# A change to a kernel

A Trainium2 kernel in raw Bass. Each change is traced through the code before it is run; then its result is given, and at the end why.

## The inputs

From the reference program:

~~~python
kernel_name = 'mk_conv_seq_d1_conv_nchw16_5d5294'
~~~

The reference program's inputs, by name, type and shape:

~~~text
x: float32 [16, 16, 197, 768]
L0_conv_down_w: float32 [192, 768]
L0_conv_down_b: float32 [192]
L0_conv_ldw_w: float32 [192, 1, 3, 3]
L0_conv_lpw_w: float32 [192, 192]
L0_conv_lnorm_g: float32 [192]
L0_conv_lnorm_b: float32 [192]
L0_conv_tdw_w: float32 [192, 1, 3]
L0_conv_tpw_w: float32 [192, 192]
L0_conv_tmlp_w1: float32 [384, 192]
L0_conv_tmlp_b1: float32 [384]
L0_conv_tmlp_w2: float32 [192, 384]
L0_conv_tmlp_b2: float32 [192]
L0_conv_tnorm_g: float32 [192]
L0_conv_tnorm_b: float32 [192]
L0_conv_attn_in_w: float32 [576, 192]
L0_conv_attn_in_b: float32 [576]
L0_conv_attn_out_w: float32 [192, 192]
L0_conv_attn_out_b: float32 [192]
L0_conv_aproj_w: float32 [192, 192]
L0_conv_aproj_b: float32 [192]
L0_conv_anorm_g: float32 [192]
L0_conv_anorm_b: float32 [192]
L0_conv_gate_w1: float32 [192, 384]
L0_conv_gate_b1: float32 [192]
L0_conv_gate_w2: float32 [576, 192]
L0_conv_gate_b2: float32 [576]
L0_conv_up_w: float32 [768, 192]
L0_conv_up_b: float32 [768]
L0_conv_cls_w: float32 [768, 192]
L0_conv_cls_b: float32 [768]
~~~

## The kernel

This version passes the check below. Parts that the changes do not touch are left out, as marked.

~~~python
from contextlib import ExitStack
import concourse.bass as bass
from concourse import mybir
F32 = mybir.dt.float32
U32 = mybir.dt.uint32
ACT = mybir.ActivationFunctionType
ALU = mybir.AluOpType
AX = mybir.AxisListType
B, T, SIDE, C, A = 16, 16, 14, 768, 192
HW = SIDE * SIDE
PT = 2 * HW
HA = A // 2
KC = C // 128
PAIRS = T // 2
NPAIR = B * PAIRS
HID = 2 * A
KH = HID // 128
TOPK, HEADS = 8, 4
# ... lines 19 to 49 left out
def after(engine, clip, step):
    steps = CHAIN[engine]
    return clip * len(steps) + (steps.index(step) + 1)
def build(nc, xp, xcls, wdown, w96, wsetup, wcls, w2, aout, v96, v48, v128, consts, out, outcls):
    ds = bass.ds
    with ExitStack() as ctx:
        def sb(name, shape, dt=F32):
            return ctx.enter_context(nc.sbuf_tensor(name, shape, dt))
        def sem(name):
            return ctx.enter_context(nc.semaphore(name))
# ... lines 60 to 66 left out
        VP = sb("VP", [128, KH + 2 * KC])
# ... lines 68 to 86 left out
        NRM = sb("NRM", [HA, 4, PAIRS, PT])
# ... lines 88 to 96 left out
        RY = sb("RY", [HA, 2, PT])
        RT = sb("RT", [HA, 2, PT])
        FT = sb("FT", [HA, 2, PT])
        FU = sb("FU", [HA, 2, 2, PT])
        FS = sb("FS", [HA, 2, B * T])
# ... lines 102 to 105 left out
        G = sb("G", [HA, 2, 2, NANC])
# ... lines 107 to 110 left out
        S = sb("S", [NANC, HEADS, NANC])
# ... lines 112 to 125 left out
        GG = sb("GG", [HA, 6])
        GB = sb("GB", [HA, 6])
        GC = sb("GC", [HA, 2])
# ... lines 129 to 140 left out
        delta_ready = sem("delta_ready")
# ... lines 142 to 146 left out
        gathered = sem("gathered")
# ... lines 148 to 154 left out
        sq_summed = sem("sq_summed")
        w1_done = sem("w1_done")
# ... lines 157 to 160 left out
        rs_first = sem("rs_first")
        rs_square = sem("rs_square")
        newton_a = sem("newton_a")
# ... lines 164 to 172 stand in the diff
        chain_act = sem("chain_act")
        chain_dve = sem("chain_dve")
        cls_loaded = sem("cls_loaded")
        cls_mean = sem("cls_mean")
# ... lines 177 to 181 left out
        def hold(eng, semaphore, value):
            eng.wait_ge(semaphore, value)
            eng.sem_inc(holds, 1)
# ... lines 185 to 199 left out
        def _(sp):
            for h in range(2):
                sp.sem_inc(stored[h], 16)
            for dst, src in ((WD[:], wdown), (W[:], w96), (XC[0:HA].rearrange("p k n -> p (k n)")[:, 0:NSETUP], wsetup),
                             (W2[:], w2), (AOUT[:], aout), (VA[:], v96), (VH[:], v48), (VP[:], v128),
                             (CST[:], consts)):
                sp.dma_start(dst, src).then_inc(wts_loaded, 16)
            def load_xa(s):
                for h in range(2):
                    sp.wait_ge(xa_used, 2 * s + (h + 1))
                    sp.dma_start(XA[:, HK * h:HK * h + HK, :], xp[s, :, HK * h:HK * h + HK, :]).then_inc(xa_loaded[h], 16)
            def load_xc(k):
                for h in range(2):
                    sp.wait_ge(stored[h], 16 * k + 16)
                    sp.dma_start(XC[:, HK * h:HK * h + HK, :], xp[k, :, HK * h:HK * h + HK, :]).then_inc(xc_loaded[h], 16)
            def store(k):
                for h in range(2):
                    sp.wait_ge(resid, KC * k + (HK * (h + 1) + 2))
                    sp.dma_start(out[k, :, HK * h:HK * h + HK, :], XC[:, HK * h:HK * h + HK, :]).then_inc(stored[h], 16)
            AHEAD = PAIRS + 2
            for s in range(AHEAD):
# ... lines 221 to 233 stand in the diff
                sp.wait_ge(stored[h], 16 * NPAIR + 16)
            sp.dma_start(XC[0:HA].rearrange("p k n -> p (k n)")[:, 0:2 * C], wcls).then_inc(cls_loaded, 16)
            sp.wait_ge(cls_out, KC)
            sp.dma_start(outcls, XA[:].rearrange("p k n -> p (k n)")[:, 0:KC * B * T]).then_inc(cls_stored, 16)
            sp.wait_ge(cls_stored, 16)
        @block.tensor
        def _(pe):
# ... lines 241 to 254 left out
            pe.sem_inc(xa_used, 2)
            for done in (w1_done, w2_done, stats_done):
                pe.sem_inc(done, 1)
            pe.wait_ge(setup_act, 1)
            pe.wait_ge(setup_dve, 7)
            def down_start(s):
                pe.wait_ge(h_ready, KH * s)
            def down_blocks(s, blocks):
                for k in blocks:
                    if k % HK == 0:
                        pe.wait_ge(xa_loaded[k // HK], 16 * s + 16)
                    for m in range(2):
                        mm = nc.tensor.matmul(PS[0:HA, m, 0:PT], WD[:, k, HA * m:HA * m + HA], XA[:, k, :],
                                              start=(k == 0), stop=(k == KC - 1))
                    if k % HK == HK - 1:
                        mm.then_inc(xa_used, 1)
            def down(s):
                down_start(s)
                down_blocks(s, range(KC))
            def local(s):
                pe.wait_ge(conv_gelu, 2 * s + 2)
                pe.wait_ge(trans_out, 2 * s + 1)
                for m in range(2):
                    for h in range(2):
                        mm = nc.tensor.matmul(PS[0:HA, 2 + m, 0:PT], LPW[:, h, HA * m:HA * m + HA], GL[:, h, :],
                                              start=(h == 0), stop=(h == 1))
                mm.then_inc(lpw_done, 1)
            def salience(s):
                pe.wait_ge(abs_summed, s + 1)
                pe.wait_ge(newton_a, s)
                nc.tensor.matmul(PS[0:1, 7, 0:PT], ONES[:, 0:1], ADS[:], start=True, stop=True).then_inc(sal_ready, 1)
            def hidden(s, blocks=range(KH), with_a=True):
# ... lines 287 to 291 left out
                for m in blocks:
# ... lines 293 to 295 left out
                    mm.then_inc(w1_done, 1)
            def transition(s):
                pe.wait_ge(local_out, s + 1)
                for k in range(KH):
                    pe.wait_ge(h_ready, KH * s + (KH + k + 1))
                    for m in range(2):
                        mm = nc.tensor.matmul(PS[0:HA, 2 + m, 0:PT], W2[:, k, HA * m:HA * m + HA], H1[:, k, :],
                                              start=(k == 0), stop=(k == KH - 1))
                mm.then_inc(w2_done, 1)
            def stats(s, with_a=True):
                for n in range(2):
                    pe.wait_ge(sq_summed, 2 * s + (n + 2))
                    if n and with_a:
                        pe.wait_ge(topk_step, 5 * s + 10)
                    mm = nc.tensor.matmul(PS[0:HA, 6 + n, 0:PT], ONES[:, 0:HA], SQS[:, n, :], start=True, stop=True)
                mm.then_inc(stats_done, 1)
            def up_block(k, m):
                pe.wait_ge(resid, KC * k + (m + 1))
                for h in range(2):
# ... lines 315 to 328 stand in the diff
                        col = part * A + hd * DH
                        for h in range(2):
                            mm = nc.tensor.matmul(PS[0:DH, 4 + part, hd * NANC:(hd + 1) * NANC], AIN[:, h, col:col + DH],
                                                  TOK[:, h, :], start=(h == 0), stop=(h == 1))
                mm.then_inc(chain_pe, 1)
            def values(c):
                pe.wait_ge(chain_dve, after("dve", c, "q"))
# ... lines 336 to 338 left out
            def scores(c):
                pe.wait_ge(chain_dve, after("dve", c, "k"))
# ... lines 341 to 343 left out
            def turn(c):
                pe.wait_ge(chain_act, after("act", c, "v"))
                pe.wait_ge(chain_dve, after("dve", c, "prob"))
# ... lines 347 to 349 left out
            def mix(c):
                pe.wait_ge(chain_dve, after("dve", c, "turned"))
# ... lines 352 to 355 left out
            def attn_out(c):
                pe.wait_ge(chain_dve, after("dve", c, "mixed"))
# ... lines 358 to 362 left out
            def anchors(c):
                pe.wait_ge(chain_dve, after("dve", c, "out"))
# ... lines 365 to 369 left out
            def mean_gate1(c):
                pe.wait_ge(chain_dve, after("dve", c, "ap_scaled"))
# ... lines 372 to 378 left out
            def anchor_var(c):
                pe.wait_ge(chain_act, after("act", c, "square"))
# ... lines 381 to 383 left out
            def gate2(c):
                pe.wait_ge(chain_act, after("act", c, "gelu"))
                for q in range(6):
                    for h in range(2):
# ... lines 388 to 453 stand in the diff
            pe.wait_ge(cls_mean, 1)
            WC = XC[0:HA].rearrange("p k n -> p (k n)")[:, 0:2 * C].rearrange("p (h n) -> p h n", h=2)
            for m in range(KC):
                pe.wait_ge(resid, KC * NPAIR + 2)
                if m >= 2:
                    pe.wait_ge(cls_out, m - 1)
                for h in range(2):
                    mm = nc.tensor.matmul(PS[:, 4 + m % 2, 0:B * T], WC[:, h, 128 * m:128 * m + 128], FS[:, h, :],
# ... lines 462 to 464 left out
        def _(act):
            act.sem_inc(h_ready, KH)
            act.sem_inc(trans_out, 1)
            act.wait_ge(setup_pe, 2)
            act.wait_ge(consts_set, 4)
            nc.scalar.activation(W1P[:], PS[0:HA, 0:2, 0:HID], ACT.Identity).then_inc(setup_act, 1)
# ... lines 471 to 477 stand in the diff
                                         PS[0:HA, h, 0:PT].rearrange("p (f r c) -> p f r c", f=2, c=SIDE),
                                         ACT.Identity, bias=vec("down_b")[:, h:h + 1]).then_inc(ph_ready, 1)
            def take_abs(s, b, j):
                act.wait_ge(delta_ready, 2 * s + 2)
                hold(act, abs_summed, s)
                for h in range(2):
                    nc.scalar.activation(AD[:, h, :], DL[:, h, ds(2 * j + 1, 2), :].rearrange("p f n -> p (f n)"), ACT.Abs,
                                         accum_out=DPS[:, h, b & 1, ds(j, 1)]).then_inc(abs_ready, 1)
            def take_local(s, j):
                act.wait_ge(lpw_done, s + 1)
                hold(act, fused, s + 1)
                nc.scalar.activation(NRM[:, 0:2, j, :], halves(2), ACT.Identity).then_inc(local_out, 1)
# ... lines 490 to 498 stand in the diff
                    nc.scalar.activation(H1[:, m, :], PS[:, (0, 1, 6)[m], 0:PT], ACT.Gelu,
                                         bias=VP[:, m:m + 1]).then_inc(h_ready, 1)
            def take_transition(s, j):
                hold(act, w2_done, s + 2)
                for h in range(2):
                    nc.scalar.activation(NRM[:, 2 + h, j, :], PS[0:HA, 2 + h, 0:PT], ACT.Identity,
                                         bias=vec("mlp_b2")[:, h:h + 1]).then_inc(trans_out, 1)
                act.wait_ge(trans_out, 2 * s + 3)
                hold(act, sq_summed, 2 * s + 2)
                nc.scalar.activation(SQ[:], NRM[:, 2:4, j, :], ACT.Square).then_inc(sq_ready, 1)
            def conv_gelus(s):
                act.wait_ge(conv_taps, 18 * s + 18)
                act.wait_ge(lpw_done, s)
                for h in range(2):
                    nc.scalar.activation(GL[:, h, :].rearrange("p (f r c) -> p f r c", f=2, c=SIDE),
                                         window(CV, h, 0), ACT.Gelu).then_inc(conv_gelu, 1)
# ... lines 515 to 523 stand in the diff
            def attn_exp(c):
                act.wait_ge(chain_dve, after("dve", c, "shifted"))
                nc.scalar.activation(S[:], S[:], ACT.Exp).then_inc(chain_act, 1)
            def anchor_squares(c):
                act.wait_ge(chain_dve, after("dve", c, "centred"))
                nc.scalar.activation(ASQ[:], XCN[:], ACT.Square).then_inc(chain_act, 1)
            def gate_gelu(c):
                act.wait_ge(chain_dve, after("dve", c, "gate1"))
                nc.scalar.activation(GH[:], GH[:], ACT.Gelu).then_inc(chain_act, 1)
            def gate_exp(c):
                act.wait_ge(chain_dve, after("dve", c, "gshift"))
                nc.scalar.activation(GT[:], GT[:], ACT.Exp).then_inc(chain_act, 1)
            def anchor_rsqrt(c):
                act.wait_ge(chain_pe, after("pe", c, "var"))
# ... lines 538 to 602 stand in the diff
                pool.wait_ge(abs_ready, 2 * s + 2)
                pool.wait_ge(sal_ready, s)
                nc.gpsimd.tensor_tensor(ADS[:], AD[:, 0, :], AD[:, 1, :], ALU.add).then_inc(abs_summed, 1)
            def sum_squares(s, n):
                pool.wait_ge(sq_ready, 2 * s + (n + 1))
                pool.wait_ge(stats_done, s + 1)
                nc.gpsimd.tensor_tensor(SQS[:, n, :], SQ[:, 0, :], SQ[:, 1, :], ALU.add).then_inc(sq_summed, 1)
# ... lines 610 to 614 left out
            def gather(s, b, j):
                pool.wait_ge(topk_step, 5 * s + 5)
                for f, frame in tokens(s):
                    for r, token in enumerate(frame):
                        last = nc.gpsimd.tensor_copy(G[:, b & 1, :, ds((2 * j + f) * TOPK + r, 1)],
                                                     PD[:, s & 1, :, ds(token + f * HW, 1)])
                last.then_inc(gathered, 1)
            def scatter(k, j):
                pool.wait_ge(fused, k + (PAIRS + 1))
                for f, frame in tokens(k):
                    for r, token in enumerate(frame):
# ... lines 626 to 654 stand in the diff
        def _(dve):
            v = nc.vector
            dve.sem_inc(newton_a, 1)
# ... lines 658 to 663 stand in the diff
            dve.wait_ge(consts_set, 4)
            dve.wait_ge(wts_loaded, 16 * (WEIGHT_LOADS - 1))
            v.tensor_reduce(WM[0:HA, 0:2], LPW, AX.X, ALU.add)
            v.tensor_reduce(WM[:, 2:2 + KH], W2[:], AX.X, ALU.add).then_inc(setup_dve, 1)
            dve.wait_ge(setup_dve, 1)
            v.tensor_scalar(WM[:, 2:2 + KH], WM[:, 2:2 + KH], 1.0 / A, None, ALU.mult).then_inc(setup_dve, 1)
            v.tensor_scalar(WM[0:HA, 0:2], WM[0:HA, 0:2], 1.0 / A, None, ALU.mult).then_inc(setup_dve, 1)
# ... lines 671 to 676 left out
            v.tensor_tensor(vec("mlp_b2"), vec("mlp_b2"), PS[0:HA, 2, 0:1].to_broadcast([HA, 2]), ALU.subtract).then_inc(setup_dve, 1)
            def delta(s, b, j):
                dve.wait_ge(ph_ready, 2 * s + 2)
                here = ph_base(j & 1)
                before = here if isinstance(j, int) and j == 0 else ph_base(1 - (j & 1)) + FP
                for f, prev in ((0, before), (1, here)):
                    v.tensor_tensor(DL[:, :, ds(2 * j + 1 + f, 1), :].rearrange("p h f (r c) -> p h (f r) c", c=SIDE),
                                    frame2(PH, here + f * FP), frame2(PH, prev), ALU.subtract).then_inc(delta_ready, 1)
            def anchor_source(s, j):
                dve.wait_ge(gathered, s)
                for f in range(2):
                    dve.wait_ge(delta_ready, 2 * s + (f + 1))
                    v.tensor_tensor(PD[:, s & 1, :, f * HW:(f + 1) * HW].rearrange("p h (r c) -> p h r c", c=SIDE),
# ... lines 690 to 699 stand in the diff
                            tap = v.tensor_scalar(TV[:, h, :], src, TDW[:, h, 0:1], None, ALU.mult)
                        else:
                            dve.wait_ge(tconv_taps, 6 * s + (2 * k + h - 1))
                            tap = v.scalar_tensor_tensor(out=TV[:, h, :], in0=src, scalar=TDW[:, h, k:k + 1],
                                                         in1=TV[:, h, :], op0=ALU.mult, op1=ALU.add)
                        tap.then_inc(tconv_taps, 1)
            def conv_taps_of(s, j, first, last):
                for step in range(first, last):
                    k, h = step // 2, step % 2
                    src = rows(PH, h, ph_base(j & 1) + (k // 3 - 1) * PITCH + (k % 3 - 1))
                    dst = rows(CV, h, 0)
                    if k == 0:
                        if h == 0:
                            dve.wait_ge(conv_gelu, 2 * s)
                        tap = v.tensor_scalar(dst, src, LDW[:, h, 0:1], None, ALU.mult)
                    else:
                        dve.wait_ge(conv_taps, 18 * s + (step - 1))
                        tap = v.scalar_tensor_tensor(out=dst, in0=src, scalar=LDW[:, h, k:k + 1], in1=dst,
                                                     op0=ALU.mult, op1=ALU.add)
# ... lines 719 to 725 stand in the diff
                    dve.wait_ge(xc_loaded[m // HK], 16 * k + 16)
                v.scalar_tensor_tensor(out=XC[:, m, :], in0=PS[:, 4 + m % 2, 0:PT], scalar=VP[:, KH + m:KH + m + 1],
                                       in1=XC[:, m, :], op0=ALU.add, op1=ALU.add).then_inc(resid, 1)
            def topk(s):
                hold(dve, sal_ready, s + 1)
# ... lines 731 to 733 left out
                for f in range(2):
                    sal = PS[0:1, 7, f * HW:(f + 1) * HW]
                    hold(dve, topk_step, 5 * s + 2)
                    v.max_index(IDN[:, f * TOPK:(f + 1) * TOPK], MX[:, f, :], sal).then_inc(topk_step, 1)
                dve.wait_ge(topk_step, 5 * s + 4)
# ... lines 739 to 766 stand in the diff
            def clip_delta(c):
                link(v.tensor_reduce(GIN[:, 0:2], DPS[:, :, c & 1, :], AX.X, ALU.add), c, "dp")
                link(v.tensor_scalar(GIN[:, 0:2], GIN[:, 0:2], 1.0 / (T * HW), None, ALU.mult), c, "dp_scaled")
                dve.wait_ge(gathered, PAIRS * c + (PAIRS + 1))
                link(v.tensor_copy(TOK[:], G[:, c & 1, :, :]), c, "tok")
            def take_heads(c):
                dve.wait_ge(chain_pe, after("pe", c, "qk"))
                for part, dst, step in ((0, QH, "q"), (1, KHD, "k")):
                    link(v.tensor_tensor(dst[:], PS[0:DH, 4 + part, 0:HEADS * NANC].rearrange("p (h n) -> p h n", h=HEADS),
                                         VH[:, part, :].unsqueeze(2).to_broadcast([DH, HEADS, NANC]), ALU.add), c, step)
            def softmax_top(c):
                dve.wait_ge(chain_pe, after("pe", c, "scores"))
# ... lines 779 to 785 left out
            def softmax_end(c):
                dve.wait_ge(chain_act, after("act", c, "exp"))
# ... lines 788 to 791 left out
            def take_turned(c):
                dve.wait_ge(chain_pe, after("pe", c, "turned"))
                link(v.tensor_copy(ST[:], PS[:, 4, 0:HEADS * NANC].rearrange("p (h n) -> p h n", h=HEADS)), c, "turned")
            def take_mixed(c):
                dve.wait_ge(chain_pe, after("pe", c, "mixed"))
                link(v.tensor_tensor(OH[:], PS[0:DH, 5, 0:HEADS * NANC].rearrange("p (h n) -> p h n", h=HEADS),
                                     VH[:, 2, :].unsqueeze(2).to_broadcast([DH, HEADS, NANC]), ALU.add), c, "mixed")
            def take_projected(c, bank, dst, bias, step):
                dve.wait_ge(chain_pe, after("pe", c, step))
# ... lines 801 to 806 left out
            def centre(c):
                dve.wait_ge(chain_pe, after("pe", c, "mean_gate1"))
                link(v.tensor_tensor(XCN[:], A2[:], PS[0:HA, 4, 0:NANC].unsqueeze(1).to_broadcast([HA, 2, NANC]),
                                     ALU.subtract), c, "centred")
                link(v.tensor_tensor(GH[:], vec("gate_b1"), PS[0:HA, 4, 256:258], ALU.add), c, "gate1")
            three = [HA, 3, 2]
            g3 = GT[:].rearrange("p (g h) -> p g h", h=2)
            def gates_top(c):
                dve.wait_ge(chain_pe, after("pe", c, "gate2"))
                link(v.tensor_tensor(GT[:], vec("gate_b2"), PS[0:HA, 4, 300:306], ALU.add), c, "gate2")
                link(v.tensor_tensor(GM[:], GT[:, 0:2], GT[:, 2:4], ALU.max), c, "gmax1")
                link(v.tensor_tensor(GM[:], GM[:], GT[:, 4:6], ALU.max), c, "gmax2")
                link(v.tensor_tensor(g3, g3, GM[:].unsqueeze(1).to_broadcast(three), ALU.subtract), c, "gshift")
            def gates_end(c):
                dve.wait_ge(chain_act, after("act", c, "gate_exp"))
# ... lines 822 to 826 left out
                link(v.tensor_tensor(GB[:], GT[:], vec("beta"), ALU.mult), c, "betas")
                link(v.tensor_tensor(GC[:], GB[:, 0:2], GB[:, 2:4], ALU.add), c, "const1")
                link(v.tensor_tensor(GC[:], GC[:], GB[:, 4:6], ALU.add), c, "const2")
            def anchor_norm(c):
                dve.wait_ge(chain_act, after("act", c, "rsqrt_sq"))
                link(v.scalar_tensor_tensor(out=AT[:], in0=PS[0:HA, 5, 0:NANC], scalar=EPSC[:], in1=AT[:],
                                            op0=ALU.add, op1=ALU.mult), c, "newton1")
                link(v.tensor_scalar(AT[:], AT[:], -0.5, 1.5, ALU.mult, ALU.add), c, "newton2")
                link(v.tensor_tensor(AY[:], AY[:], AT[:], ALU.mult), c, "newton3")
# ... lines 836 to 918 stand in the diff
            for m in range(KC):
                dve.wait_ge(cls_mm, m + 1)
                v.scalar_tensor_tensor(out=XK[:, m, :], in0=PS[:, 4 + m % 2, 0:B * T],
                                       scalar=VP[:, KH + KC + m:KH + KC + m + 1], in1=XK[:, m, :],
                                       op0=ALU.add, op1=ALU.add).then_inc(cls_out, 1)
# ... lines 924 to 967 left out
~~~

## The check

Each version is built for the chip and then run in the instruction-level simulator with its race detector on. The run must end, and the outputs must be finite and agree with the reference within bounds. A version can fail by a data race, a semaphore race, a deadlock, NaN or inf, wrong values, a read of memory that it has not written, or a refusal by the build. The simulator fills memory that was never written with NaN and refuses most reads of bytes that still belong to an earlier tile.

## Change 1, to the kernel above

~~~diff
--- before.py
+++ after.py
@@ -164,9 +164,11 @@
         newton_b = sem("newton_b")
         newton_c = sem("newton_c")
         normed = sem("normed")
+        normed_trans = sem("normed_trans")
         weighted = sem("weighted")
         fused = sem("fused")
         scattered = sem("scattered")
+        frames_summed = sem("frames_summed")
         up_done = sem("up_done")
         resid = sem("resid")
         chain_pe = sem("chain_pe")
@@ -221,13 +223,15 @@
                 load_xa(s)
                 if s == 1:
                     sp.wait_ge(setup_pe, 2)
+                    load_xc(0)
             with sp.Fori(0, NPAIR - AHEAD) as k:
-                load_xc(k)
                 load_xa(k + AHEAD)
                 store(k)
-            with sp.Fori(NPAIR - AHEAD, NPAIR) as k:
-                load_xc(k)
+                load_xc(k + 1)
+            with sp.Fori(NPAIR - AHEAD, NPAIR - 1) as k:
                 store(k)
+                load_xc(k + 1)
+            store(NPAIR - 1)
             sp.wait_ge(xa_used, 2 * NPAIR + 2)
             sp.dma_start(XA[:].rearrange("p k n -> p (k n)")[:, 0:KC * B * T], xcls).then_inc(cls_loaded, 16)
             for h in range(2):
@@ -315,14 +319,20 @@
                     mm = nc.tensor.matmul(PS[:, 4 + m % 2, 0:PT], UP[:, h, 128 * m:128 * m + 128],
                                           FU[:, k & 1, h, :], start=(h == 0), stop=(h == 1))
                 mm.then_inc(up_done, 1)
-            def up(k, s=None):
+            def up(k):
                 pe.wait_ge(scattered, k + 2)
                 for m in range(KC):
                     up_block(k, m)
-                    if s is not None and m == 1:
-                        salience(s)
+            def up_after_chain(k, c):
+                pe.wait_ge(scattered, k + 2)
+                for m, step in ((0, "gate2"), (1, "newton1")):
+                    pe.wait_ge(chain_dve, after("dve", c, step))
+                    up_block(k, m)
+                for m in range(2, KC):
+                    up_block(k, m)
             def heads(c):
-                pe.wait_ge(resid, KC * PAIRS * c + 2)
+                if not isinstance(c, int) or c:
+                    pe.wait_ge(resid, KC * PAIRS * c - (KC - 2))
                 pe.wait_ge(chain_dve, after("dve", c, "tok"))
                 for part in range(2):
                     for hd in range(HEADS):
@@ -388,66 +398,81 @@
                         mm = nc.tensor.matmul(PS[0:HA, 4, 300 + q:301 + q], GW2[:, h, HA * q:HA * q + HA], GH[:, h:h + 1],
                                               start=(h == 0), stop=(h == 1))
                 mm.then_inc(chain_pe, 1)
-            down(0)
-            salience(0)
-            down(1)
-            local(0)
-            salience(1)
-            hidden(0)
-            transition(0)
-            with pe.Fori(2, PAIRS) as j:
-                down(j)
-                stats(j - 2)
-                local(j - 1)
-                salience(j)
-                hidden(j - 1)
-                transition(j - 1)
-            with pe.Fori(1, B) as b:
+            def upper_half(s):
+                local(s - 1)
+                hidden(s - 1, (0,))
+                salience(s)
+                hidden(s - 1, (1, 2))
+                transition(s - 1)
+            def first_pair(b):
                 s, c = b * PAIRS, b - 1
+                down_start(s)
+                down_blocks(s, (0, 1, 2))
                 heads(c)
-                down_start(s)
-                down_blocks(s, (0, 1))
+                down_blocks(s, (3,))
                 values(c)
                 scores(c)
-                down_blocks(s, (2, 3, 4, 5))
+                down_blocks(s, (4, 5))
                 turn(c)
                 stats(s - 2)
                 mix(c)
                 local(s - 1)
                 attn_out(c)
-                salience(s)
                 hidden(s - 1, (0,))
                 anchors(c)
+                salience(s)
                 hidden(s - 1, (1, 2))
                 mean_gate1(c)
                 transition(s - 1)
                 anchor_var(c)
                 gate2(c)
+            def other_pairs(b):
                 with pe.Fori(1, PAIRS) as j:
                     s = b * PAIRS + j
-                    down(s)
+                    k = s - (PAIRS + 1)
+                    down_start(s)
+                    down_blocks(s, (0, 1))
+                    pe.wait_ge(scattered, k + 2)
+                    for m in range(4):
+                        up_block(k, m)
+                        if m < 3:
+                            down_blocks(s, (m + 2,))
                     stats(s - 2)
-                    local(s - 1)
-                    up(s - (PAIRS + 1), s)
-                    hidden(s - 1)
-                    transition(s - 1)
-                up(b * PAIRS - 1)
-            s, c = NPAIR - 1, B - 1
+                    down_blocks(s, (5,))
+                    up_block(k, 4)
+                    up_block(k, 5)
+                    upper_half(s)
+            down(0)
+            salience(0)
+            down(1)
+            upper_half(1)
+            with pe.Fori(2, PAIRS) as j:
+                down(j)
+                stats(j - 2)
+                upper_half(j)
+            first_pair(1)
+            with pe.Fori(2, B) as b:
+                other_pairs(b - 1)
+                first_pair(b)
+                up_after_chain((b - 1) * PAIRS - 1, b - 1)
+            other_pairs(B - 1)
+            s, c = NPAIR, B - 1
             heads(c)
             values(c)
             scores(c)
-            stats(s - 1, False)
-            local(s)
+            stats(s - 2, False)
             turn(c)
+            local(s - 1)
             mix(c)
-            hidden(s, (0, 1, 2), False)
+            hidden(s - 1, (0, 1, 2), False)
             attn_out(c)
-            transition(s)
+            transition(s - 1)
             anchors(c)
             mean_gate1(c)
-            stats(s, False)
+            stats(s - 1, False)
             anchor_var(c)
             gate2(c)
+            up_after_chain(s - PAIRS - 1, c)
             with pe.Fori(NPAIR - PAIRS, NPAIR) as k:
                 up(k)
             pe.wait_ge(cls_loaded, 32)
@@ -471,7 +496,6 @@
             act.wait_ge(setup_dve, 7)
             def take_ph(s, j):
                 act.wait_ge(xa_used, 2 * s + 4)
-                act.wait_ge(gathered, s)
                 hold(act, delta_ready, 2 * s)
                 for h in range(2):
                     nc.scalar.activation(window(PH, h, ph_base(j & 1)),
@@ -490,9 +514,10 @@
                 act.wait_ge(local_out, s + 1)
                 hold(act, sq_summed, 2 * s + 1)
                 nc.scalar.activation(SQ[:], NRM[:, 0:2, j, :], ACT.Square).then_inc(sq_ready, 1)
-            def gelus(s):
+            def tconv_gelu_of(s):
                 act.wait_ge(tconv_taps, 6 * s + 6)
                 nc.scalar.activation(TV[:], TV[:], ACT.Gelu).then_inc(tconv_gelu, 1)
+            def hidden_gelus(s):
                 act.wait_ge(w2_done, s + 1)
                 for m in range(KH):
                     act.wait_ge(w1_done, KH * s + (m + 2))
@@ -515,9 +540,15 @@
             def rsqrts(s):
                 act.wait_ge(stats_done, s + 2)
                 act.wait_ge(normed, s + 1)
+                act.wait_ge(normed_trans, s + 1)
                 nc.scalar.activation(RY[:], halves(6), ACT.Abs_reciprocal_sqrt, bias=EPSC[:]).then_inc(rs_first, 1)
                 act.wait_ge(rs_first, s + 1)
                 nc.scalar.activation(RT[:], RY[:], ACT.Square).then_inc(rs_square, 1)
+            def weigh(k, j):
+                hold(act, fused, k + PAIRS)
+                for h in range(2):
+                    nc.scalar.activation(FT[:, h, :], NRM[:, 2 + h, j, :], ACT.Identity, bias=GC[:, h:h + 1],
+                                         scale=GG[:, 2 + h:3 + h]).then_inc(weighted, 1)
             def take_values(c):
                 act.wait_ge(chain_pe, after("pe", c, "v"))
                 nc.scalar.activation(VV[:], PS[:, 4, 0:A], ACT.Identity).then_inc(chain_act, 1)
@@ -538,65 +569,72 @@
                 nc.scalar.activation(AY[:], PS[0:HA, 5, 0:NANC], ACT.Abs_reciprocal_sqrt, bias=EPSC[:]).then_inc(chain_act, 1)
                 act.wait_ge(chain_act, after("act", c, "rsqrt"))
                 nc.scalar.activation(AT[:], AY[:], ACT.Square).then_inc(chain_act, 1)
-            take_ph(0, 0)
-            take_abs(0, 0, 0)
-            conv_gelus(0)
-            take_ph(1, 1)
-            take_abs(1, 0, 1)
-            take_local(0, 0)
-            gelus(0)
-            take_transition(0, 0)
-            conv_gelus(1)
-            with act.Fori(2, PAIRS) as j:
-                take_ph(j, j)
-                rsqrts(j - 2)
-                take_abs(j, 0, j)
-                take_local(j - 1, j - 1)
-                gelus(j - 1)
-                take_transition(j - 1, j - 1)
-                conv_gelus(j)
-            with act.Fori(1, B) as b:
+            def first_pair(b):
                 s, c = b * PAIRS, b - 1
                 take_values(c)
                 attn_exp(c)
                 take_ph(s, 0)
                 rsqrts(s - 2)
+                conv_gelus(s - 1)
                 take_abs(s, b, 0)
+                tconv_gelu_of(s - 1)
                 take_local(s - 1, PAIRS - 1)
-                gelus(s - 1)
+                hidden_gelus(s - 1)
                 anchor_squares(c)
                 gate_gelu(c)
                 take_transition(s - 1, PAIRS - 1)
-                conv_gelus(s)
                 gate_exp(c)
                 anchor_rsqrt(c)
+                act.wait_ge(chain_dve, after("dve", c, "const2"))
+                weigh(s - PAIRS, 0)
+            def pair(s, b, j):
+                take_ph(s, j)
+                conv_gelus(s - 1)
+                take_abs(s, b, j)
+                tconv_gelu_of(s - 1)
+                take_local(s - 1, j - 1)
+                hidden_gelus(s - 1)
+                take_transition(s - 1, j - 1)
+            def other_pairs(b):
                 with act.Fori(1, PAIRS) as j:
                     s = b * PAIRS + j
-                    take_ph(s, j)
+                    weigh(s - PAIRS, j)
                     rsqrts(s - 2)
-                    take_abs(s, b, j)
-                    take_local(s - 1, j - 1)
-                    gelus(s - 1)
-                    take_transition(s - 1, j - 1)
-                    conv_gelus(s)
-            s, c = NPAIR - 1, B - 1
+                    pair(s, b, j)
+            take_ph(0, 0)
+            take_abs(0, 0, 0)
+            pair(1, 0, 1)
+            with act.Fori(2, PAIRS) as j:
+                rsqrts(j - 2)
+                pair(j, 0, j)
+            first_pair(1)
+            with act.Fori(2, B) as b:
+                other_pairs(b - 1)
+                first_pair(b)
+            other_pairs(B - 1)
+            s, c = NPAIR, B - 1
             take_values(c)
             attn_exp(c)
-            rsqrts(s - 1)
-            take_local(s, PAIRS - 1)
-            gelus(s)
-            take_transition(s, PAIRS - 1)
+            rsqrts(s - 2)
+            conv_gelus(s - 1)
+            tconv_gelu_of(s - 1)
+            take_local(s - 1, PAIRS - 1)
+            hidden_gelus(s - 1)
+            take_transition(s - 1, PAIRS - 1)
             anchor_squares(c)
             gate_gelu(c)
-            rsqrts(s)
+            rsqrts(s - 1)
             gate_exp(c)
             anchor_rsqrt(c)
+            act.wait_ge(chain_dve, after("dve", c, "const2"))
+            with act.Fori(0, PAIRS) as j:
+                weigh(NPAIR - PAIRS + j, j)
         @block.gpsimd
         def _(pool):
             pool.memset(PH[:], 0.0).then_inc(consts_set, 1)
             pool.memset(DL[:, :, 0, :], 0.0).then_inc(consts_set, 1)
             pool.memset(DL[:, :, T + 1, :], 0.0).then_inc(consts_set, 1)
-            for done in (gathered, sq_summed, scattered):
+            for done in (gathered, sq_summed, scattered, normed_trans):
                 pool.sem_inc(done, 1)
             pool.wait_ge(consts_set, 4)
             def sum_abs(s):
@@ -626,29 +664,48 @@
                         at = FU[:, k & 1, :, ds(token + f * HW, 1)]
                         last = nc.gpsimd.tensor_tensor(at, at, Z[:, :, ds((2 * j + f) * TOPK + r, 1)], ALU.add)
                 last.then_inc(scattered, 1)
-            sum_abs(0)
-            gather(0, 0, 0)
-            with pool.Fori(1, PAIRS) as j:
-                sum_abs(j)
-                sum_squares(j - 1, 0)
-                gather(j, 0, j)
-                sum_squares(j - 1, 1)
-            with pool.Fori(1, B) as b:
+            def norm_transition(s, j):
+                hold(pool, newton_c, s + 1)
+                at = NRM[:, 2:4, j, :]
+                nc.gpsimd.tensor_tensor(at, at, RY[:, 1:2, :].to_broadcast([HA, 2, PT]), ALU.mult).then_inc(normed_trans, 1)
+            def first_pair(b):
                 s = b * PAIRS
                 sum_abs(s)
                 sum_squares(s - 1, 0)
+                norm_transition(s - 2, PAIRS - 2)
                 gather(s, b, 0)
                 sum_squares(s - 1, 1)
                 scatter(s - PAIRS, 0)
+            def other_pairs(b):
                 with pool.Fori(1, PAIRS) as j:
                     s = b * PAIRS + j
+                    scatter(s - PAIRS, j)
                     sum_abs(s)
                     sum_squares(s - 1, 0)
+                    norm_transition(s - 2, (j + (PAIRS - 2)) & (PAIRS - 1))
                     gather(s, b, j)
                     sum_squares(s - 1, 1)
-                    scatter(s - PAIRS, j)
+            sum_abs(0)
+            gather(0, 0, 0)
+            sum_abs(1)
+            sum_squares(0, 0)
+            gather(1, 0, 1)
+            sum_squares(0, 1)
+            with pool.Fori(2, PAIRS) as j:
+                sum_abs(j)
+                sum_squares(j - 1, 0)
+                norm_transition(j - 2, j - 2)
+                gather(j, 0, j)
+                sum_squares(j - 1, 1)
+            first_pair(1)
+            with pool.Fori(2, B) as b:
+                other_pairs(b - 1)
+                first_pair(b)
+            other_pairs(B - 1)
             sum_squares(NPAIR - 1, 0)
+            norm_transition(NPAIR - 2, PAIRS - 2)
             sum_squares(NPAIR - 1, 1)
+            norm_transition(NPAIR - 1, PAIRS - 1)
             with pool.Fori(0, PAIRS) as j:
                 scatter(NPAIR - PAIRS + j, j)
         @block.vector
@@ -658,6 +715,7 @@
             dve.sem_inc(normed, 1)
             dve.sem_inc(fused, PAIRS)
             dve.sem_inc(resid, 2)
+            dve.sem_inc(frames_summed, 2)
             dve.sem_inc(up_done, 2 * KC)
             v.memset(EPSC[:], EPS)
             v.memset(ONES[:], 1.0 / A).then_inc(consts_set, 1)
@@ -690,10 +748,13 @@
                                     frame2(PH, ph_base(j & 1) + f * FP),
                                     DL[:, :, ds(2 * j + 1 + f, 1), :].rearrange("p h f (r c) -> p h (f r) c", c=SIDE),
                                     ALU.add).then_inc(ph_delta, 1)
-            def tconv(s, j, with_a=True):
-                dve.wait_ge(w1_done, KH * s + 1)
-                dve.wait_ge(delta_ready, 2 * s + (4 if with_a else 2))
-                for k in range(3):
+            def tconv(s, j, taps, with_a=True):
+                for k in taps:
+                    if k == 0:
+                        dve.wait_ge(w1_done, KH * s + 1)
+                        dve.wait_ge(delta_ready, 2 * s + 2)
+                    if k == 2 and with_a:
+                        dve.wait_ge(delta_ready, 2 * s + 4)
                     for h in range(2):
                         src = DL[:, h, ds(2 * j + k, 2), :].rearrange("p f n -> p (f n)")
                         if k == 0:
@@ -719,7 +780,7 @@
                     tap.then_inc(conv_taps, 1)
             def frame_sums(k):
                 dve.wait_ge(scattered, k + 2)
-                v.tensor_reduce(FS[:, :, ds(2 * k, 2)], FU[:, k & 1, :, :].rearrange("p h (f n) -> p h f n", f=2), AX.X, ALU.add)
+                v.tensor_reduce(FS[:, :, ds(2 * k, 2)], FU[:, k & 1, :, :].rearrange("p h (f n) -> p h f n", f=2), AX.X, ALU.add).then_inc(frames_summed, 1)
             def residual(k, m):
                 dve.wait_ge(up_done, KC * k + (m + 1 + 2 * KC))
                 if m % HK == 0:
@@ -739,28 +800,24 @@
                 v.tensor_copy(IDX[0:1, s & (2 * PAIRS - 1), :], IDN[:]).then_inc(topk_step, 1)
             def fuse(k, j):
                 dve.wait_ge(up_done, KC * k + KC)
-                dve.wait_ge(fused, k + PAIRS)
-                for h in range(2):
-                    v.tensor_scalar(FT[:, h, :], NRM[:, 2 + h, j, :], GG[:, 2 + h:3 + h], GC[:, h:h + 1],
-                                    ALU.mult, ALU.add).then_inc(weighted, 1)
+                dve.wait_ge(frames_summed, k + 1)
                 for h in range(2):
                     dve.wait_ge(weighted, 2 * k + (h + 1))
                     last = v.scalar_tensor_tensor(out=FU[:, k & 1, h, :], in0=NRM[:, h, j, :], scalar=GG[:, h:h + 1],
                                                   in1=FT[:, h, :], op0=ALU.mult, op1=ALU.add)
                 last.then_inc(fused, 1)
-            def finalize(s, j):
+            def newton_start(s):
                 dve.wait_ge(rs_square, s + 1)
                 v.scalar_tensor_tensor(out=RT[:], in0=halves(6), scalar=EPSC[:], in1=RT[:],
                                        op0=ALU.add, op1=ALU.mult).then_inc(newton_a, 1)
+            def newton_end(s, j):
                 dve.wait_ge(newton_a, s + 2)
                 v.tensor_scalar(RT[:], RT[:], -0.5, 1.5, ALU.mult, ALU.add).then_inc(newton_b, 1)
                 dve.wait_ge(newton_b, s + 1)
                 v.tensor_tensor(RY[:], RY[:], RT[:], ALU.mult).then_inc(newton_c, 1)
                 dve.wait_ge(newton_c, s + 1)
-                for n in range(2):
-                    last = v.tensor_tensor(NRM[:, 2 * n:2 * n + 2, j, :], NRM[:, 2 * n:2 * n + 2, j, :],
-                                           RY[:, n:n + 1, :].to_broadcast([HA, 2, PT]), ALU.mult)
-                last.then_inc(normed, 1)
+                at = NRM[:, 0:2, j, :]
+                v.tensor_tensor(at, at, RY[:, 0:1, :].to_broadcast([HA, 2, PT]), ALU.mult).then_inc(normed, 1)
             def link(instruction, c, step):
                 instruction.then_inc(chain_dve, 1)
                 dve.wait_ge(chain_dve, after("dve", c, step))
@@ -836,83 +893,113 @@
                 dve.wait_ge(scattered, PAIRS * c + 1)
                 link(v.tensor_tensor(Z[:], XCN[:], AY[:].unsqueeze(1).to_broadcast([HA, 2, NANC]), ALU.mult), c, "znorm")
                 link(v.tensor_tensor(Z[:], Z[:], GG[:, 4:6].unsqueeze(2).to_broadcast([HA, 2, NANC]), ALU.mult), c, "z")
-            def front(s, b, j):
-                delta(s, b, j)
-                anchor_source(s, j)
-            def finish(k):
-                frame_sums(k)
-                for m in range(KC):
-                    residual(k, m)
-            front(0, 0, 0)
-            topk(0)
-            conv_taps_of(0, 0, 0, 18)
-            front(1, 0, 1)
-            tconv(0, 0)
-            topk(1)
-            conv_taps_of(1, 1, 0, 18)
-            with dve.Fori(2, PAIRS) as j:
-                front(j, 0, j)
-                tconv(j - 1, j - 1)
-                finalize(j - 2, j - 2)
-                topk(j)
-                conv_taps_of(j, j, 0, 18)
-            with dve.Fori(1, B) as b:
+            def first_pair(b, with_up):
                 s, c = b * PAIRS, b - 1
+                conv_taps_of(s - 1, 1, 0, 7)
                 clip_delta(c)
                 take_heads(c)
+                conv_taps_of(s - 1, 1, 7, 9)
                 softmax_top(c)
+                conv_taps_of(s - 1, 1, 9, 11)
                 softmax_end(c)
+                conv_taps_of(s - 1, 1, 11, 13)
                 take_turned(c)
-                front(s, b, 0)
+                conv_taps_of(s - 1, 1, 13, 16)
                 take_mixed(c)
-                tconv(s - 1, PAIRS - 1)
+                conv_taps_of(s - 1, 1, 16, 18)
                 take_projected(c, 4, A1, "out_b", "out")
-                finalize(s - 2, PAIRS - 2)
+                tconv(s - 1, PAIRS - 1, (0, 1))
+                newton_start(s - 2)
+                delta(s, b, 0)
+                tconv(s - 1, PAIRS - 1, (2,))
                 take_anchors(c)
+                anchor_source(s, 0)
+                centre(c)
+                newton_end(s - 2, PAIRS - 2)
+                gates_top(c)
                 topk(s)
-                centre(c)
-                conv_taps_of(s, 0, 0, 8)
-                gates_top(c)
-                conv_taps_of(s, 0, 8, 18)
                 gates_end(c)
                 anchor_norm(c)
                 fuse(s - PAIRS, 0)
+                if with_up:
+                    for m in range(KC):
+                        residual(s - PAIRS - 1, m)
+                    frame_sums(s - PAIRS - 1)
+            def other_pairs(b):
                 with dve.Fori(1, PAIRS) as j:
                     s = b * PAIRS + j
                     k = s - (PAIRS + 1)
-                    front(s, b, j)
-                    tconv(s - 1, j - 1)
-                    finalize(s - 2, (j + (PAIRS - 2)) & (PAIRS - 1))
+                    fuse(s - PAIRS, j)
+                    conv_taps_of(s - 1, j - 1, 0, 5)
+                    for m in range(4):
+                        residual(k, m)
+                        conv_taps_of(s - 1, j - 1, 4 * m + 5, min(4 * m + 9, 18))
+                    newton_start(s - 2)
+                    tconv(s - 1, j - 1, (0, 1))
+                    delta(s, b, j)
+                    tconv(s - 1, j - 1, (2,))
+                    residual(k, 4)
+                    residual(k, 5)
+                    anchor_source(s, j)
                     frame_sums(k)
-                    for m in range(KC):
-                        residual(k, m)
-                        conv_taps_of(s, j, m, m + 1)
-                        if m == 3:
-                            topk(s)
-                    conv_taps_of(s, j, KC, 18)
-                    fuse(s - PAIRS, j)
-                finish(b * PAIRS - 1)
-            s, c = NPAIR - 1, B - 1
+                    newton_end(s - 2, (j + (PAIRS - 2)) & (PAIRS - 1))
+                    topk(s)
+            delta(0, 0, 0)
+            anchor_source(0, 0)
+            topk(0)
+            conv_taps_of(0, 0, 0, 18)
+            tconv(0, 0, (0, 1))
+            delta(1, 0, 1)
+            tconv(0, 0, (2,))
+            anchor_source(1, 1)
+            topk(1)
+            with dve.Fori(2, PAIRS) as j:
+                conv_taps_of(j - 1, j - 1, 0, 18)
+                tconv(j - 1, j - 1, (0, 1))
+                newton_start(j - 2)
+                delta(j, 0, j)
+                tconv(j - 1, j - 1, (2,))
+                anchor_source(j, j)
+                newton_end(j - 2, j - 2)
+                topk(j)
+            first_pair(1, False)
+            with dve.Fori(2, B) as b:
+                other_pairs(b - 1)
+                first_pair(b, True)
+            other_pairs(B - 1)
+            s, c = NPAIR, B - 1
             clip_delta(c)
             take_heads(c)
             softmax_top(c)
             softmax_end(c)
-            finalize(s - 1, PAIRS - 2)
+            newton_start(s - 2)
             take_turned(c)
-            tconv(s, PAIRS - 1, False)
+            conv_taps_of(s - 1, 1, 0, 18)
+            tconv(s - 1, PAIRS - 1, (0, 1, 2), False)
             take_mixed(c)
+            newton_end(s - 2, PAIRS - 2)
             take_projected(c, 4, A1, "out_b", "out")
             take_anchors(c)
             centre(c)
-            finalize(s, PAIRS - 1)
+            newton_start(s - 1)
+            newton_end(s - 1, PAIRS - 1)
             gates_top(c)
             gates_end(c)
             anchor_norm(c)
             fuse(NPAIR - PAIRS, 0)
+            for m in range(KC):
+                residual(NPAIR - PAIRS - 1, m)
+            frame_sums(NPAIR - PAIRS - 1)
             with dve.Fori(1, PAIRS) as j:
-                fuse(NPAIR - PAIRS + j, j)
-                finish(NPAIR - PAIRS - 1 + j)
-            finish(NPAIR - 1)
+                k = NPAIR - PAIRS + j
+                fuse(k, j)
+                for m in range(KC):
+                    residual(k - 1, m)
+                frame_sums(k - 1)
+            for m in range(KC):
+                residual(NPAIR - 1, m)
+            frame_sums(NPAIR - 1)
+            dve.wait_ge(frames_summed, NPAIR + 2)
             v.tensor_scalar(FS[:], FS[:], 1.0 / HW, None, ALU.mult).then_inc(cls_mean, 1)
             XK = XA[:].rearrange("p k n -> p (k n)")[:, 0:KC * B * T].rearrange("p (k n) -> p k n", k=KC)
             dve.wait_ge(cls_loaded, 32)
~~~

### Trace

1. The hunks, in order.
   - Semaphores `normed_trans` and `frames_summed` are added.
   - SP: `load_xc(0)` moves to s==1; later loads follow the store (XC, `stored`, `xc_loaded`).
   - PE: `up` loses its salience argument; `up_after_chain` is added; `heads` waits for `resid` at 48c-4 (banks 4, 5).
   - PE schedule: down blocks interleave with up blocks; `upper_half` puts salience between hidden block 0 and blocks 1, 2 (banks 0, 1, 6, 7).
   - ACT: `take_ph` loses `act.wait_ge(gathered, s)`; gelus are split; `rsqrts` gains the `normed_trans` wait; `weigh` writes FT from NRM, GG and GC; `conv_gelus(s - 1)` now follows `take_ph(s)`.
   - Pool: `norm_transition` scales NRM[2:4] by RY[1]; scatter moves to the front of a pair.
   - DVE: `frames_summed` initial 2; tconv takes taps; `fuse` drops its FT writes; finalize is split; a new schedule.

2. XC. Does `load_xc(0)` overwrite setup weights still in use? It follows `load_xa(1)`, whose `sp.wait_ge(xa_used, 2 * s + (h + 1))` asks 3 and 4. PE gives 2 in setup and the rest from `down(0)`, which follows `pe.wait_ge(setup_act, 1)` and `pe.wait_ge(setup_dve, 7)`. Setup is over.
   - Loop k=0: `load_xa(10)` h=1 waits xa_used 22, all of down(9). That sits behind up_block(0,3), which needs residual(0,1) and so XC 0, already loaded. Store(0), then load_xc(1).
   - The second loop runs 118..126 and loads up to 127, and `store(127)` ends it. No cycle.

3. Banks 4 and 5. `heads(c)` waits 48c-4; initial 2 leaves 48c-6 residuals, pairs through 8c-2. The last up of `other_pairs(b-1)` has k=8(b-1)+7-9=8c-2. Exact. For c=0 there are none.
   - `up_after_chain(8c-1, c)` waits "gate2" before bank 4 and "newton1" before bank 5. Those are DVE's last reads of each bank, and newton1 follows ACT's rsqrt read.
   - For b=1, `other_pairs(1)` j=1 writes bank 4 after scattered 2, which needs fuse(0), issued after newton1. Ordered.

4. The removed `gathered` wait. Can `take_ph(s)` overwrite a PH slot still read by pair s-2? The readers are delta(s-2), conv_taps(s-2), anchor_source(s-2) and delta(s-1). `hold(act, delta_ready, 2 * s)` means delta(s-1) has finished; the other three are earlier on DVE, and the Trainium skill's PSUM page calls that queue strict FIFO. conv_gelus(s-2) also waited for 18 taps, earlier on ACT.
   - A second question: conv_taps(s-1) may now run beside take_ph(s). They use opposite `ph_base` slots; the shifts are one row and one column. The bodies of `rows`, `window` and `ph_base` are left out, so the padding between slots cannot be checked. Nothing printed shows an overlap.

5. Banks 0, 1, 6, 7. hidden(s-1) block 0 overwrites bank 0 holding down(s): local(s-1) before it waits conv_gelu 2s, and conv_gelus(s-1) follows take_ph(s) on ACT.
   - Block 2 writes bank 6 after salience(s), whose `pe.wait_ge(newton_a, s)` means newton_start(s-2) has read banks 6 and 7. In the tail there is no salience; `mix(c)` waits "turned", which follows newton_start(126) on DVE.
   - stats(126, False) has no topk wait, yet `heads` waited "tok", after topk(127). Each is covered.

6. norm_transition. `normed_trans` starts at 1; rsqrts(0) asks 1, rsqrts(2) asks 3 = norm 0 and 1 done, rsqrts(127) asks 128. newton_c s+1 is the inc of newton_end(s). Index: first_pair uses 6; j=1 gives 7 and j=7 gives 5, matching s-2. Operands are SBUF only, legal for GpSimd. RY[1] is not rewritten until rsqrts, after that wait.
   - Does `weigh(127, 7)` read NRM before norm_transition(127)? ACT waited only normed_trans 128. But weigh holds fused 135, so fuse(126) is done, which waits frames_summed 127, hence frame_sums(124), hence scatter(124), queued after norm_transition(127) on Pool. A GpSimd instruction finishes only when all eight cores are done (Trainium skill, GPSIMD page), each core in order. Closed.

7. FT, GC, GG. weigh(k) holds fused k+8, so fuse(k-1) has read FT. fuse(k) waits weighted 2k+h+1. GC for clip c is read after "const2"; gates_end(c+1) waits gate_exp, later than clip c's weighs on ACT. take_local(s) asks fused s+1, so fuse(s-8) has read NRM[0:2]; fuse(s-8) had waited for weighted, so weigh(s-8) has read NRM[2:4] before take_transition(s) rewrites it. fuse(127) reads DVE's own normalised NRM[0:2]: the `link` waits between order it.

8. FU. fuse(k) waits up_done 6k+6; minus 12, up(k-2) is complete; frames_summed k+1 means frame_sums(k-2). Both lie in the previous pair. `dve.wait_ge(frames_summed, NPAIR + 2)` is 130 = 2+128. Correct.

9. Deadlock, middle pair s=8b+j.
   - ACT weigh needs fuse(s-9), past. DVE fuse, then taps 0-5 and residual 0; ranges 5-9, 9-13, 13-17, 17-18 give 18. PE up blocks 2 and 3 need residuals 0 and 1. stats(s-2) needs the previous pair's squares and topk(s-1).
   - ACT rsqrts, take_ph; DVE newton_start, taps 0-1, delta, tap 2 (delta_ready 2s+2, its own). Up blocks 4 and 5 need residuals 2 and 3. topk needs salience, which needs take_abs and the Pool sum. No back edge.

10. Deadlock, first_pair and tail.
   - PE runs mix, local, attn_out; DVE runs take_mixed, taps 16-18, out. local gets its gelu after taps 18, and attn_out follows. hidden 0 needs tconv, after out. topk sits after gates_top, while salience precedes gate2 on PE. Pool's norm_transition(s-2) precedes gather(s); newton_end is before topk.
   - In the tail, local(127) follows turn, and DVE takes turned, then the taps. stats(127) precedes anchor_var; rsqrts(127) follows centred and gate1, given by centre(c). up_after_chain(119), then 120..127. Chain step order is unchanged on all three engines. All proceeds.

11. Weighing: the riskiest new access is the PH write beside conv_taps(s-1), separated by `ph_base(j & 1)`, with its geometry unprinted. The next is weigh(127), closed by `dve.wait_ge(frames_summed, k + 1)` and Pool order. No fault follows from the printed lines; the forecast is a pass.

Verdict before the run: it passes the check (chance of passing: 79 in 100).

### Result

The version passed the check.

## Why change 1 passed

A near version failed with a data race:

~~~text
RaceCondition: Single-core race (core 0)
READ(FS) without proper synchronization with prior op WRITE(FS) which is DVE instruction #6476, but this READ is only synchronized with DVE instructions through #6473.
Prior Instruction I-8663 : DVE TensorReduce wait:S[scattered]>=129 out=[dt.float32@FS_set+254:[[512, 96], [256, 2], [1, 2]]] in=[dt.float32@FU_set+784:[[1568, 96], [196, 4], [1, 196]]] op=AluOpType.add axis=AxisListType.X  update:S[frames_summed]++1
[cut]
~~~

From that version to this one:

~~~diff
--- before.py
+++ after.py
@@ -1000,4 +1000,5 @@
                 residual(NPAIR - 1, m)
             frame_sums(NPAIR - 1)
+            dve.wait_ge(frames_summed, NPAIR + 2)
             v.tensor_scalar(FS[:], FS[:], 1.0 / HW, None, ALU.mult).then_inc(cls_mean, 1)
             XK = XA[:].rearrange("p k n -> p (k n)")[:, 0:KC * B * T].rearrange("p (k n) -> p k n", k=KC)
~~~

The weakest place is the end of DVE: `frame_sums(NPAIR - 1)` writes FS, and `v.tensor_scalar(FS[:], ...)` reads it at once on the same engine. The rule comes from the Trainium skill's VectorE page: the automatic DRAIN between two DVE ops does not make the data visible, so this same-engine read-after-write through memory needs a wait or an explicit drain between the two. The message enforces the same rule.

The line that keeps it is `dve.wait_ge(frames_summed, NPAIR + 2)`. The count starts at 2 and gets 128 increments, so 130 means that every frame sum has finished.

The near version lacks only that line. Its message names the TensorReduce with `wait:S[scattered]>=129`, which is k = 127, as DVE #6476, and says the FS read is synchronized only through #6473. That fits the code: up_block(127, 5) waits `resid` 768, which with the initial 2 means residual(127, 3). Residuals 4 and 5 and the frame sum are the three instructions after it.

In the kernel before the change, `finish` ran `frame_sums(k)` before the residuals, so the same PE round trip also covered the last FS write. The change moves it behind them and adds the wait that this order needs.

On a chip. No chip run of this version is shown, and a pass in the simulator leaves that open.

The trace in hindsight. Step 8 decided it: it recounts 130 = 2 + 128 for `frames_summed`. It files this under FU and stops at "Correct", without saying that `tensor_scalar` reads FS directly behind its writer, or that the old order had protected it through `up_done`. So it tests the right line but not the hazard.

Step 4 rests on the left-out `ph_base`, `rows` and `window`; step 11 ranked that doubt first. The pass settles it for the simulator only. Step 5 rests partly on the unprinted body of `hidden`. The weigh(127) chain in step 6 recounts: fused 135, frames_summed 127, scattered 126.

To carry over. When a change moves a DVE write behind the instructions whose round trip through another engine had ordered it before a later DVE read, check for a wait on that write's own completion and recount its value, initial increments included.
